# A change to a kernel

A Trainium2 kernel in raw Bass. Each change is traced through the code before it is run; then its result is given, and at the end why.

## The inputs

From the reference program:

~~~python
kernel_name = 'mk_perceiver_d4_seqx_r4_4b2e55'
~~~

The reference program's inputs, by name, type and shape:

~~~text
x: float32 [32, 32, 256]
ctx_768: float32 [32, 257, 192]
mask_BxS2_bk0: bool [32, 257]
mask_BxS_bf1: bool [32, 32]
mask_BxS2_bf1: bool [32, 257]
L0_xattn_ln_x_g: float32 [192]
L0_xattn_ln_x_b: float32 [192]
L0_xattn_ln_l_g: float32 [256]
L0_xattn_ln_l_b: float32 [256]
L0_xattn_qn_g: float32 [64]
L0_xattn_kn_g: float32 [64]
L0_xattn_Wq: float32 [256, 256]
L0_xattn_Wkv: float32 [512, 192]
L0_xattn_Wlkv: float32 [512, 256]
L0_xattn_Wo: float32 [256, 256]
L0_xattn_bo: float32 [256]
L0_attn_P_q: float32 [16, 256, 64]
L0_attn_P_k: float32 [16, 256, 64]
L0_attn_P_v: float32 [16, 256, 64]
L0_attn_P_o: float32 [16, 256, 64]
L0_ffn_gW1: float32 [256, 256]
L0_ffn_gb1: float32 [256]
L0_ffn_gW2: float32 [8, 256]
L0_ffn_gb2: float32 [8]
L0_ffn_eW1: float32 [8, 1024, 256]
L0_ffn_eb1: float32 [8, 1024]
L0_ffn_eW2: float32 [8, 256, 1024]
L0_ffn_eb2: float32 [8, 256]
L1_xattn_Wq: float32 [256, 128]
L1_xattn_Wk: float32 [192, 128]
L1_xattn_Wv: float32 [192, 256]
L1_xattn_W_film_in: float32 [256, 512]
L1_xattn_b_film_in: float32 [512]
L1_xattn_W_film_out: float32 [256, 512]
L1_xattn_b_film_out: float32 [512]
L1_xattn_g_norm_in: float32 [256]
L1_xattn_b_norm_in: float32 [256]
L1_xattn_g_norm_out: float32 [256]
L1_xattn_b_norm_out: float32 [256]
L1_xattn_g_ffn: float32 [256]
L1_xattn_b_ffn: float32 [256]
L1_xattn_W1: float32 [256, 1024]
L1_xattn_b1: float32 [1024]
L1_xattn_W2: float32 [1024, 256]
L1_xattn_b2: float32 [256]
L1_xattn_log_dt: float32 [256]
L1_xattn_A_re: float32 [256, 64]
L1_xattn_A_im: float32 [256, 64]
L1_xattn_C_re: float32 [256, 64]
L1_xattn_C_im: float32 [256, 64]
L1_xattn_D_skip: float32 [256]
L1_xattn_mod_gate: float32 []
L1_attn_W_q: float32 [256, 256]
L1_attn_W_k: float32 [256, 256]
L1_attn_W_v: float32 [256, 256]
L1_attn_W_o: float32 [256, 256]
L1_attn_log_c: float32 []
L1_attn_beta: float32 []
L1_attn_attention_bias: float32 []
L1_ffn_Ws: float32 [256, 8]
L1_ffn_bs: float32 [8]
L1_ffn_Wg: float32 [8, 256, 688]
L1_ffn_Wu: float32 [8, 256, 688]
L1_ffn_Wd: float32 [8, 688, 256]
L2_xattn_Wq: float32 [256, 1024]
L2_xattn_Wk: float32 [192, 1024]
L2_xattn_Wv: float32 [192, 1024]
L2_xattn_Wo: float32 [1024, 256]
L2_xattn_bo: float32 [256]
L2_attn_Wk: float32 [256, 256]
L2_attn_bk: float32 [256]
L2_attn_Wv: float32 [256, 256]
L2_attn_bv: float32 [256]
L2_attn_Wq: float32 [256, 256]
L2_attn_bq: float32 [256]
L2_attn_Wkp: float32 [256, 256]
L2_attn_bkp: float32 [256]
L2_attn_Wqp: float32 [256, 256]
L2_attn_bqp: float32 [256]
L2_attn_phase_scale: float32 [256]
L2_attn_ln_g: float32 [256]
L2_attn_ln_b: float32 [256]
L2_attn_Wo: float32 [256, 256]
L2_attn_bo: float32 [256]
L2_ffn_weight: float32 [256, 256]
L2_ffn_bias: float32 [256]
L3_xattn_Wq: float32 [256, 256]
L3_xattn_bq: float32 [256]
L3_xattn_Wk: float32 [192, 256]
L3_xattn_bk: float32 [256]
L3_xattn_Wv: float32 [192, 256]
L3_xattn_bv: float32 [256]
L3_xattn_Wo: float32 [256, 256]
L3_xattn_bo: float32 [256]
L3_attn_q_c: float32 [64, 256]
L3_attn_beta: float32 [16]
L3_attn_Wq: float32 [256, 256]
L3_attn_bq: float32 [256]
L3_attn_Wk: float32 [256, 256]
L3_attn_bk: float32 [256]
L3_attn_Wv: float32 [256, 256]
L3_attn_bv: float32 [256]
L3_attn_Wo: float32 [256, 256]
L3_attn_bo: float32 [256]
L3_ffn_w_gate: float32 [768, 256]
L3_ffn_w_up: float32 [768, 256]
L3_ffn_w_down: float32 [256, 768]
~~~

## The kernel

This version passes the check below. Parts that the changes do not touch are left out, as marked.

~~~python
from contextlib import ExitStack
import numpy as np
import concourse.bass as bass
from concourse import mybir
F32 = mybir.dt.float32
F32R = mybir.dt.float32r
BF16 = mybir.dt.bfloat16
U8 = mybir.dt.uint8
U32 = mybir.dt.uint32
I32 = mybir.dt.int32
ALU = mybir.AluOpType
ACT = mybir.ActivationFunctionType
AX = mybir.AxisListType.X
P = 128
NB, NS, D = 32, 32, 256
NT = NB * NS
TILES = NT // P
BT = P // NS
DC = D // P
# ... lines 20 to 29 left out
class Queue:
    def __init__(self, name):
        self.name, self.ops, self.sem, self.n, self.seen = name, [], None, 0, {}
# ... lines 33 to 46 left out
        self.ops.append(lambda e, s=self.sem: fn(e).then_inc(s, 1))
# ... lines 48 to 51 left out
    def now(self):
        return (self.sem, self.n) if self.n else None
# ... lines 54 to 58 left out
    def rearrange(self, form, **sizes):
        return Pair(self.high.rearrange(form, **sizes), self.low.rearrange(form, **sizes))
class Slot:
    def __init__(self, t, sem=None):
        self.t, self.free, self.sem, self.n = t, [], sem, 0
class Ring:
    def __init__(self, slots):
        self.slots, self.i = slots, 0
    def next(self):
        self.i += 1
        return self.slots[(self.i - 1) % len(self.slots)]
# ... lines 70 to 81 left out
    at, n = {}, 0
    for name, a in pieces.items():
        at[name] = (a.shape[0], n, n + a.shape[1])
# ... lines 85 to 111 left out
    same = (tok[:, None] // NS == tok[None, :] // NS)
# ... lines 113 to 194 left out
    at, arrays = {}, {}
# ... lines 196 to 214 left out
class Core:
# ... lines 216 to 218 left out
    def __init__(self, nc, ctx, dram, at):
        self.nc, self.ctx, self.dram, self.at = nc, ctx, dram, at
# ... lines 221 to 232 left out
        self.banks = Ring([Slot(ctx.enter_context(nc.psum_tensor(f"bank{i}", [P, HALF], F32))[:, :])
# ... lines 234 to 255 left out
    def begin(self, name, nxt):
# ... lines 257 to 274 left out
        self.next = (nxt, self.areas[1 - area])
        self.block_no += 1
        for b in self.banks.slots:
            b.free = []
    def fence(self):
        now = [q.now() for q in (self.pe, self.dve, self.act, self.pool)]
        for q in (self.pe, self.dve, self.act, self.pool, self.sp):
            q.wait(now)
    def end(self):
        self.ends.append([q.now() for q in (self.pe, self.dve, self.act, self.pool)])
# ... lines 285 to 293 left out
    def tmp(self, cols, rows=P):
        a = self.scratch[:rows, self.used:self.used + cols]
        self.used += cols
        assert self.used <= self.scratch_cols, (self.name, self.used)
        return a
# ... lines 299 to 319 left out
        return self.tt(pair.low, x, pair.high.bitcast(F32), ALU.subtract, d, q=q)
# ... lines 321 to 326 left out
    def copy(self, q, out, in_, *tickets):
        if q is self.act:
            return q(lambda e: e.activation(out, in_, ACT.Copy), *tickets)
        return q(lambda e: e.tensor_copy(out, in_), *tickets)
    def tt(self, out, a, b, op, *tickets, q=None):
        return (q or self.dve)(lambda e: e.tensor_tensor(out, a, b, op), *tickets)
# ... lines 333 to 347 left out
    def af(self, out, in_, func, *tickets, bias=0.0, scale=1.0, accum=None):
        if accum is None:
            return self.act(lambda e: e.activation(out, in_, func, bias=bias, scale=scale), *tickets)
        return self.act(lambda e: e.activation(out, in_, func, bias=bias, scale=scale, accum_out=accum), *tickets)
# ... lines 352 to 380 left out
    def project(self, dst, w, k, src, outs, ready, bias=None, scale=None, func=None):
        done = []
        for o in range(outs):
            for h in range(2):
# ... lines 385 to 389 left out
                if func is not None:
                    d = self.af(dst[:, o, cols], b.t, func, m, bias=bb)
# ... lines 392 to 412 left out
def l1_ffn(c):
# ... lines 414 to 449 left out
    b.free = [cp]
# ... lines 451 to 455 left out
    ex = c.af(wt[:, :, 1], wt[:, :, 1], ACT.Exp, d1)
# ... lines 457 to 466 left out
    gact = Ring([Slot(c.spare(HALF)) for _ in range(4)])
# ... lines 468 to 471 left out
    for e_ in range(E):
        hid_done = [[], []]
        for h in range(2):
            cols = slice(h * HALF, (h + 1) * HALF)
            for f in range(FC):
# ... lines 477 to 482 left out
                a = c.af(g.t[:n], bg.t[:n], ACT.Silu, mg, g.free)
# ... lines 484 to 505 left out
def phase_sin(c, out, y, tmp, shift, ready):
# ... lines 507 to 512 left out
    return c.af(out, out, ACT.Sin, r)
def l2_attn(c):
# ... lines 515 to 517 left out
    key, val, qry, kp, qp, cs, tmp = (big() for _ in range(7))
# ... lines 519 to 546 left out
    for t in range(TILES):
        c.tt(c.X[:, t, :], c.X[:, t, :], c.XN[:, t, :], ALU.add, c.dve.now())
# ... lines 549 to 557 left out
        b.free = [d]
# ... lines 559 to 561 left out
    one, allp = c.tmp(1), c.tmp(1)
# ... lines 563 to 569 left out
    b.free = [m]
# ... lines 571 to 573 left out
def l2_ffn(c):
# ... lines 575 to 600 left out
    res = Ring([Slot((c.tmp(D), c.tmp(D // 2).bitcast(BF16))) for _ in range(2)])
# ... lines 602 to 607 left out
        b.free = [d]
        d = c.copy(c.dve, yb, y, d)
        r.free = [c.tt(c.X[:, t, :], yb, c.X[:, t, :], ALU.add, d)]
def l3_ffn(c):
    H, HC, BLK = 768, 6, 32
    QMAX = 32767.0
    ready, xt = c.enter()
    one = c.const("ones")[:, 0:1]
# ... lines 616 to 671 left out
    sig = Ring([Slot(c.tmp(NT)) for _ in range(1)])
    m = []
    for f in range(HC):
        s = sig.next()
        a = c.af(s.t, gate[:, f], ACT.Sigmoid, g[f], s.free)
# ... lines 677 to 680 left out
        s.free = [a]
# ... lines 682 to 697 left out
def softmax_rows(c, s3, n, ready, normalise=True):
# ... lines 699 to 702 left out
    a = c.af(s3, s3, ACT.Exp, a)
# ... lines 704 to 708 left out
def l0_attn(c):
    H, DK = 16, 64
# ... lines 711 to 717 left out
    slots = Ring([Slot((c.tmp(H * NS), c.tmp(H), c.tmp(H), c.tmp(H))) for _ in range(2)])
    vals = Ring([Slot(c.tmp(H * DK)) for _ in range(2)])
    outs = Ring([Slot(c.tmp(HC * P)) for _ in range(2)])
    own_buf = Slot(c.tmp(H * NS))
    for t in range(TILES):
        sl = slots.next()
# ... lines 724 to 740 left out
        a = c.af(s3, s3, ACT.Exp, a)
# ... lines 742 to 746 left out
        own_buf.free = [a2]
# ... lines 748 to 760 left out
        sl.free = [d]
# ... lines 762 to 771 left out
        v.free = [m]
        c.add_output(o.t.rearrange("p (k n) -> p k n", k=HC), c.wc("wo", HC), HC, od, tiles=[t], cols=slice(0, P))
        o.free = [c.pe.now()]
def l0_ffn(c):
    E, HC = 8, 8
    w1_ring = Ring([Slot(c.tmp(E * DC * P), c.new_sem(f"hidden_weights{i}")) for i in range(2)])
# ... lines 778 to 811 left out
    b.free = [g1, g2, g3]
# ... lines 813 to 815 left out
    for half in range(2):
# ... lines 817 to 826 left out
        for f in range(HC):
# ... lines 828 to 832 left out
            d = c.af(hid[:, f, cols], b.t, ACT.Relu, m)
# ... lines 834 to 839 left out
    w2_ring = Ring([Slot(xs[:, i * HC * HALF:(i + 1) * HC * HALF], c.new_sem(f"output_weights{i}")) for i in range(2)])
    for s in w2_ring.slots:
        s.free = [m]
# ... lines 843 to 859 left out
        s.free = [m]
        if p_ + 2 < E // 2:
            nxt.append(load(w2_ring, c.dram["s_eW2"][p_ + 2]))
def l1_attn(c):
    H, DH, EPS = 16, 16, 1e-5
    NH = TILES * H
    ready, xt = c.enter()
    def softplus(x):
        y, z = c.tmp(1), c.tmp(1)
        a = c.ts(y, x, -1.0, None, ALU.mult, None, c.w_ready)
        a = c.tt(y, y, x, ALU.min, a)
        a = c.af(y, y, ACT.Exp, a)
        a = c.af(y, y, ACT.Ln, a, bias=1.0)
        a2 = c.ts(z, x, 0.0, None, ALU.max, None, c.w_ready)
        return z, c.tt(z, z, y, ALU.add, a, a2)
    cc, a0 = softplus(c.w("logc"))
    bp, a1 = softplus(c.w("beta"))
    rc, irc, edge, negc, twoc, slope, negab = (c.tmp(1) for _ in range(7))
    a = c.af(rc, cc, ACT.Sqrt, a0)
    a = c.recip(rc, a, out=irc)
    consts = [c.ts(edge, irc, EPS, None, ALU.subtract, None, a),
              c.ts(negc, cc, -1.0, None, ALU.mult, None, a0),
              c.ts(twoc, cc, 2.0, None, ALU.mult, None, a0),
              c.ts(slope, bp, irc, -1.0, ALU.mult, ALU.mult, a, a1),
              c.ts(negab, c.w("ab"), -1.0, None, ALU.mult, None, c.w_ready)]
    tok = lambda a: a.rearrange("p (t d) -> p t d", t=TILES)
    heads = lambda a: a.rearrange("p t (h d) -> p (t h) d", h=H)
    qkv, done = [], []
    for n in ("wq", "wk", "wv"):
        dst = tok(c.tmp(TILES * D))
        dd = []
        for t in range(0, TILES, 2):
            b = c.banks.next()
            for j in range(2):
                m = c.mm(b.t[:, j * D:(j + 1) * D],
                         [(c.XT[:, k, (t + j) * P:(t + j + 1) * P], c.wc(n, DC)[:, k]) for k in range(DC)],
                         b.free, xt)
            d = c.copy(c.act if t % 4 else c.dve, dst[:, t:t + 2], b.t, m)
            b.free = [d]
            dd.append(d)
        qkv.append(dst)
        done.append(dd)
    sq = tok(c.tmp(TILES * D))
    def norm2(v, ready):
        n2 = c.tmp(NH)
        a = c.tt(sq, v, v, ALU.mult, ready, c.dve.now())
        return n2, c.reduce(n2, heads(sq), ALU.add, a)
    def exp_factor(n2, ready):
        vn, f = c.tmp(NH), c.tmp(NH)
        a = c.af(vn, n2, ACT.Sqrt, ready)
        a = c.ts(vn, vn, EPS, rc, ALU.max, ALU.mult, a, consts)
        a = c.af(f, vn, ACT.Tanh, a)
        a = c.recip(vn, a)
        return f, c.tt(f, f, vn, ALU.mult, a)
    def log_factor(n2, ready):
        y, z, g = c.tmp(NH), c.tmp(NH), c.tmp(NH)
        a = c.af(y, n2, ACT.Sqrt, ready)
        a = c.ts(y, y, EPS, None, ALU.max, None, a)
        b = c.ts(z, y, edge, rc, ALU.min, ALU.mult, a, consts)
        a = c.ts(y, y, rc, 2.0, ALU.mult, ALU.mult, b)
        a = c.recip(y, a)
        b = c.ts(g, z, -1.0, 1.0, ALU.mult, ALU.add, b)
        b = c.recip(g, b)
        b = c.stt(g, z, 1.0, g, ALU.add, ALU.mult, b)
        b = c.af(g, g, ACT.Ln, b)
        return g, c.tt(g, g, y, ALU.mult, a, b)
    def times(v, f, ready):
        return c.tt(heads(v), heads(v), each(f, DH), ALU.mult, ready)
    def to_ball_and_back(v, ready):
        n2, a = norm2(v, ready)
        f, b = exp_factor(n2, a)
        a = times(v, f, b)
        n2, a = norm2(v, a)
        f, b = log_factor(n2, a)
        return times(v, f, b)
    q, k, v = qkv
    sides = []
    for x, d in ((q, done[0]), (k, done[1])):
        n2, a = norm2(x, d)
        f, a = exp_factor(n2, a)
        a = times(x, f, a)
        n2, b = norm2(x, a)
        sides.append((n2, b, a))
    vdone = to_ball_and_back(v, done[2])
    (xns, xns_ok, q_ok), (_, kb, k_ok) = sides
    onemc = c.tmp(NH)
    om = c.ts(onemc, xns, negc, 1.0, ALU.mult, ALU.add, xns_ok, consts)
    qT = c.XT
    kT = c.XN.rearrange("p t d -> p (t d)").rearrange("p (k n) -> p k n", k=DC)
# ... lines 949 to 966 stand in the diff
            for i in range(DC):
                m1 = c.mm(bxy.t[r, i * D:(i + 1) * D],
                          [(qT[:, i, t * P + s * NS:t * P + (s + 1) * NS], kbd.t[:, i, :, r])], bxy.free, qd, e1)
                m2 = c.mm(by.t[r, i * D:(i + 1) * D], [(c.const("ones")[:, :NS], k2.t[:, i, :, r])], by.free, e2)
        kbd.free, k2.free = [m1, e2], [m2]
        hs = slice(t * H, (t + 1) * H)
        y3 = yns.t.rearrange("p (h n) -> p h n", h=H)
        d3 = dist[:, t].rearrange("p (h n) -> p h n", h=H)
        a = c.copy(c.act, yns.t, by.t, m2, yns.free)
        by.free = [a]
        b = c.stt(dist[:, t], bxy.t, -2.0, yns.t, ALU.mult, ALU.add, m1, a)
        bxy.free = [b]
        b = c.tt(d3, d3, each(xns[:, hs], NS), ALU.add, b)
        a = c.ts(yns.t, yns.t, negc, 1.0, ALU.mult, ALU.add, b)
        a = c.tt(y3, y3, each(onemc[:, hs], NS), ALU.mult, a, om)
        a = c.ts(yns.t, yns.t, EPS, None, ALU.max, None, a)
        a = c.recip(yns.t, a)
        b = c.tt(dist[:, t], dist[:, t], yns.t, ALU.mult, a)
        yns.free = [b]
        dd.append(b)
    u = dist.rearrange("p t n -> p (t n)")
    r2 = c.tmp(TILES * H * NS)
    a = c.ts(u, u, twoc, EPS, ALU.mult, ALU.max, dd)
    a = c.stt(r2, u, 2.0, u, ALU.add, ALU.mult, a)
    a = c.af(r2, r2, ACT.Sqrt, a)
    a = c.tt(u, u, r2, ALU.add, a)
    a = c.af(u, u, ACT.Ln, a, bias=1.0)
    a = c.ts(u, u, slope, negab, ALU.mult, ALU.add, a)
# ... lines 995 to 1011 stand in the diff
        bd.free = [m]
        d = c.copy(c.act, out[:, t], b.t[:, :D], m)
        b.free = [d]
        od.append(d)
    sq = tok(r2[:, :TILES * D])
    a = to_ball_and_back(out, [od, c.dve.now(), m])
    oT = c.XT
    f = c.to_features(out, oT, [a] * TILES)
    c.add_output(oT, c.wc("wo", DC), DC, f)
def l3_attn(c):
    H, DH, C = 16, 16, 64
    HP = H // 2
    ready, xt = c.enter()
    big = lambda: c.tmp(DC * NT).rearrange("p (k n) -> p k n", k=DC)
    xs = c.XN.rearrange("p t d -> p (t d)").rearrange("p (k n) -> p k n", k=DC)
    perm = [c.copy(q, xs[:, k].rearrange("p (b s) -> p b s", b=NB), c.XT[:, k].rearrange("p (s b) -> p b s", b=NB), xt)
            for k, q in ((0, c.dve), (1, c.pool))]
    q3, k3 = big(), big()
    kd = c.project(k3, c.wc("wk", DC), DC, xs, DC, perm, bias=c.w("bk"))
    qd = c.project(q3, c.wc("wq", DC), DC, xs, DC, perm, bias=c.w("bq"))
    temp = c.tmp(DC)
    a = c.af(temp, c.w("beta"), ACT.Exp, c.w_ready, scale=-1.0)
    qd = [c.ts(q3[:, k], q3[:, k], temp[:, k:k + 1], 1.0 / np.sqrt(DH), ALU.mult, ALU.mult, a, qd) for k in range(DC)]
    v3 = c.tmp(TILES * D).rearrange("p (t d) -> p t d", t=TILES)
    vd = []
    for t in range(TILES):
        b = c.banks.next()
        m = c.mm(b.t[:, :D], [(xs[:, k, t * P:(t + 1) * P], c.wc("wv", DC)[:, k]) for k in range(DC)]
                 + [(c.const("ones")[0:1, :P], c.w("bv"))], b.free, perm)
        d = c.copy(c.act, v3[:, t], b.t[:, :D], m)
        b.free = [d]
        vd.append(d)
    cw = c.tmp(HP * NT).rearrange("p (g n) -> p g n", g=HP)
    mx = Ring([Slot(c.tmp(NB // 2)) for _ in range(4)])
    qc = c.w("qc").rearrange("p (k g m) -> p k g m", k=DC, g=HP // DC)
    cd = [[], []]
    for half in range(2):
        for g in range(HP):
            cols = slice(half * HALF, (half + 1) * HALF)
            b = c.banks.next()
            k = g * DC // HP
            m = c.mm(b.t, [(qc[:, k, g % (HP // DC)], k3[:, k, cols])], b.free, kd)
            x = mx.next()
            b3 = b.t.rearrange("p (b s) -> p b s", s=NS)
            a = c.reduce(x.t, b3, ALU.max, m, x.free)
            a = c.tt(cw[:, g, cols].rearrange("p (b s) -> p b s", s=NS), b3, each(x.t, NS), ALU.subtract, a)
            b.free = x.free = [a]
            cd[half].append(c.af(cw[:, g, cols], cw[:, g, cols], ACT.Exp, a))
    HU = H // DC
    ring = lambda n, cols: Ring([Slot(c.tmp(cols)) for _ in range(n)])
    cwTs, rns, scs, wTs = ring(2, HU * C), ring(2, HU * C), ring(3, HU * C), ring(1, HU * C)
    qbds, ams, bms = ring(1, HU * P), ring(2, HU * P), ring(1, HU * P)
    o_ = Slot(c.tmp(D))
    maxima, totals = ring(2, HU), ring(3, HU)
    oT = c.XT
    outd = []
    UNITS = TILES * DC
    of = [{} for _ in range(UNITS)]
    def turn_keys(u):
        t, k = divmod(u, DC)
        cols = slice(t * P, (t + 1) * P)
        of[u]["cwT"] = cwT = cwTs.next()
        b = c.banks.next()
        for g in range(4):
            m = c.transpose(b.t[:, g * P:(g + 1) * P], cw[:, 4 * k + g, cols], b.free, cd[t // 4])
        of[u]["cwT_ok"] = d = c.copy(c.act, cwT.t, b.t, m, cwT.free)
        b.free = [d]
        of[u]["qbd"] = qbd = qbds.next()
        of[u]["qbd_ok"] = c.tt(qbd.t.rearrange("p (h n) -> p h n", h=HU), rows_of(q3[:, k, cols], HU),
                               each(c.const("head16"), P), ALU.mult, qd, qbd.free, q=c.pool)
    def norms(u):
        t, k = divmod(u, DC)
        cols = slice(t * P, (t + 1) * P)
        of[u]["rn"], of[u]["am"] = rn, am = rns.next(), ams.next()
        b = c.banks.next()
        m = c.mm(b.t, [(c.const("causal"), of[u]["cwT"].t)], b.free, of[u]["cwT_ok"])
        of[u]["rn_ok"] = d = c.recip(b.t, m, rn.free, out=rn.t)
        b.free = [d]
        ad = []
        for g in range(2):
            b = c.banks.next()
            m = c.mm(b.t, [(k3[:, k, cols], of[u]["qbd"].t[:, g * HALF:(g + 1) * HALF])], b.free, kd, of[u]["qbd_ok"])
# ... lines 1094 to 1099 left out
    def scores(u):
# ... lines 1101 to 1107 left out
        cwT.free = am.free = [m]
        a = c.tt(s_.t, b.t, rn.t, ALU.mult, m, of[u]["rn_ok"], s_.free)
        b.free = [a]
# ... lines 1111 to 1113 left out
        mx.free = [a]
        of[u]["exp"] = c.af(s3, s3, ACT.Exp, a)
# ... lines 1116 to 1121 left out
        rn.free = [a2]
        of[u]["w_ok"] = c.tt(s3, s3, each(sm.t, C), ALU.mult, a1, a2)
        sm.free = [of[u]["w_ok"]]
# ... lines 1125 to 1131 left out
        b.free = s_.free = [d]
    def pairs(u):
# ... lines 1134 to 1137 left out
        bd = []
        for odd in range(2):
# ... lines 1140 to 1147 left out
            bd.append(d)
        of[u]["wT"].free = [m]
        of[u]["bm_ok"] = bd
# ... lines 1151 to 1158 left out
        bm.free = [m]
        of[u]["o_ok"] = d = c.copy(c.act, o_.t[:, k * P:(k + 1) * P], b.t[:, :P], m, o_.free)
        b.free = [d]
# ... lines 1162 to 1165 left out
        o_.free = [m]
# ... lines 1167 to 1170 left out
        b.free = [d]
# ... lines 1172 to 1189 left out
class Context:
    def __init__(self, c, slots):
        self.c = c
        self.cols = CK + 3 * (DV + 1)
        self.ring = Ring([Slot(c.tmp(self.cols), c.new_sem(f"{c.name}_context{i}")) for i in range(slots)])
        c.sp.wait(c.ends[-1] if c.ends else None)
        self.queue, self.asked = [], 0
        for _ in range(slots):
# ... lines 1198 to 1206 left out
    def next(self):
        return self.queue.pop(0)
# ... lines 1209 to 1225 left out
def exp_keys(c, bank, n, p_slot, stat, m):
    nmax, total = stat.t
    a = c.dve(lambda e: e.tensor_reduce(nmax, bank.t[:, :n], AX.X, ALU.max, negate=True), m, stat.free)
    a = c.af(p_slot.t[:, :n], bank.t[:, :n], ACT.Exp, a, p_slot.free, bias=nmax, accum=total)
    bank.free = [a]
    return a
def divide_keys(c, n, p_slot, stat, ready):
    _, total = stat.t
    a = c.recip(total, ready)
    a = c.ts(p_slot.t[:, :n], p_slot.t[:, :n], total, None, ALU.mult, None, a, q=c.pool)
    stat.free = [a]
    return a
def raw_attention(c, heads, aug_k, aug_v, queries, finish):
# ... lines 1239 to 1242 left out
    values = Ring([Slot(c.part(ctx.cols - CK)) for _ in range(2)])
    probs = Ring([Slot(c.spare(G) if i < 3 else c.tmp(G)) for i in range(2 * R)])
    stats = Ring([Slot((c.tmp(1), c.tmp(1))) for _ in range(2 * R)])
    pts = Ring([Slot([c.part(R * P) for _ in range(3)]) for _ in range(2)])
# ... lines 1247 to 1258 left out
        cx.free = [of[s]["k_ok"], of[s]["v_ok"]]
        ctx.ask()
    def scores(s):
        t, i = divmod(s, BT)
        out = []
        for r in range(R):
            b, p, st = c.banks.next(), probs.next(), stats.next()
            m = c.mm_split(b.t[:, :GE], [
                (q[:rows, i, 4 * r:4 * r + 4].rearrange("p h q -> p (h q)"), keys.t[:rows, c0:c0 + GE])
                for q, rows, c0 in zip(qslot.t, (P, aug_k - P), (CT0, CT1))], b.free, turned[t], of[s]["k_ok"])
            out.append((p, st, exp_keys(c, b, G, p, st, m)))
        qslot.free = keys.free = [m]
# ... lines 1271 to 1281 left out
        for p, _ in of[s]["p"]:
# ... lines 1283 to 1296 left out
        pt.free = v.free = [m]
    turn(0)
    split_keys(0)
    for s in range(NB + 3):
# ... lines 1301 to 1308 left out
        if s >= 3 and (s - 3) % BT == BT - 1:
            t = (s - 3) // BT
            finish(t, pc.t[0], pc.t[1], sums[t])
            pc.free = [c.pe.now()]
# ... lines 1313 to 1316 left out
def l2_xattn(c):
    H, DK = 16, 64
# ... lines 1319 to 1347 left out
        qt.free = [m]
        return done
    def finish(t, pa, pb, pr):
# ... lines 1351 to 1362 left out
        ot.free = [c.pe.now()]
    raw_attention(c, H, DV, DV, queries, finish)
def l3_xattn(c):
    H, DK = 16, 16
# ... lines 1367 to 1369 left out
    qd = c.project(q3, c.wc("wq", DC), DC, c.XT, DC, xt, bias=c.w("bq"))
    qd = [c.ts(q3[:, k], q3[:, k], DK ** -0.5, None, ALU.mult, None, qd) for k in range(DC)]
    wk = c.w("wk").rearrange("p (h f) -> p h f", h=H)
    wv = [c.w(n).rearrange("p (h f) -> p h f", h=H) for n in ("wv0", "wv1")]
    def queries(t, slot):
        return head_queries(c, lambda h: wk[:, h], H, DV + 1, lambda h: q3[:, h // 8], slice(t * P, (t + 1) * P),
                            None, qd, slot)
    def finish(t, pa, pb, pr):
# ... lines 1378 to 1383 left out
        b.free = [d]
        c.add_output(ot.t, c.wc("wo", DC), DC, [d, ready], c.w("bo"), tiles=[t], cols=slice(0, P))
        ot.free = [c.pe.now()]
# ... lines 1387 to 1402 left out
def l0_xattn(c):
    H, DK, RMS_EPS = 4, 64, 1e-8
# ... lines 1405 to 1409 left out
    tmp = c.tmp(TILES * D).rearrange("p (t d) -> p t d", t=TILES)
# ... lines 1411 to 1416 left out
    qd = []
    for t in range(0, TILES, 2):
# ... lines 1419 to 1423 left out
        b.free = [d]
        qd.append(d)
# ... lines 1426 to 1432 left out
    a = c.tt(c.XN, q, q, ALU.mult, qd)
# ... lines 1434 to 1438 left out
    qd = c.to_features(q, qT, [a] * TILES)
    z = c.pool(lambda e: e.memset(qbd, 0.0))
    q5 = qbd.rearrange("p (k b h q) -> p k b h q", k=DC, b=NB, h=H)
    bd = []
    for k in range(DC):
        for odd in range(2):
            r = slice(odd * DK, odd * DK + DK)
            bd.append(c.copy(c.dve if odd else c.act, q5[r, k, :, 2 * k + odd],
                             qT[r, k].rearrange("p (b q) -> p b q", b=NB), qd, z))
# ... lines 1448 to 1462 left out
    b.free = [l1, l2]
    xn = Ring([Slot((c.tmp(2 * DV).rearrange("p (k d) -> p k d", k=2), c.tmp(24))) for _ in range(2)])
    xnT = Ring([Slot((c.tmp(2 * P), c.tmp(2 * P))) for _ in range(2)])
    k3 = Ring([Slot(c.tmp(3 * D)) for _ in range(2)])
    v3 = Ring([Slot(c.tmp(3 * D)) for _ in range(3)])
    sq = Slot((c.tmp(3 * D), c.tmp(3 * H)))
    kT = Ring([Slot(c.tmp(DC * KEYS).rearrange("p (k n) -> p k n", k=DC)) for _ in range(2)])
    probs = Ring([Slot(c.tmp(KEYS)) for _ in range(2)])
    stats = Ring([Slot((c.tmp(1), c.tmp(1))) for _ in range(2)])
    pts = Ring([Slot(c.tmp(3 * P)) for _ in range(2)])
    ot = Slot(c.tmp(DC * P).rearrange("p (k n) -> p k n", k=DC))
    for s in k3.slots:
        s.free = [c.pool(lambda e, s=s: e.memset(s.t, 0.0))]
    every, sums = c.banks, c.banks.slots[6:]
    c.banks = Ring(every.slots[:6])
# ... lines 1478 to 1497 left out
        cx.free = [nd]
# ... lines 1499 to 1502 left out
        x, _ = xs.t
# ... lines 1504 to 1507 left out
        xs.free = [m]
# ... lines 1509 to 1511 left out
        b.free = [d1, d2]
        of[s]["xt_ok"] = [d1, d2]
    def keys_values(s):
        xt = of[s]["xt"]
        of[s]["k"], of[s]["v"] = ks, vs = k3.next(), v3.next()
        kd, vd = [], []
        for i in range(3):
# ... lines 1519 to 1529 left out
            kd.append(c.copy(e, ks.t[:n, i * D:(i + 1) * D], b.t[:n, :D], m, ks.free))
            vd.append(c.copy(e, vs.t[:n, i * D:(i + 1) * D], b.t[:n, D:], m, vs.free))
            b.free = [kd[-1], vd[-1]]
        xt.free = [m]
        of[s]["squares"] = c.af(sq.t[0], ks.t, ACT.Square, kd, sq.free)
# ... lines 1535 to 1545 left out
        sq.free = [a]
# ... lines 1547 to 1559 left out
        ks.free = [m]
        of[s]["kt_ok"] = td
    def scores(s):
# ... lines 1563 to 1566 left out
        m = c.mm(b.t[:, :KEYS], [(pick(c, s), mask)] + [(q4[:, k, s], kt.t[:, k]) for k in range(DC)],
                 b.free, bd, of[s]["kt_ok"], mask_ok)
        kt.free = [m]
# ... lines 1570 to 1576 left out
        p.free = [m]
        d1 = c.copy(c.act, pt.t[:, :2 * P], b.t[:, :2 * P], m, pt.free)
        d2 = c.copy(c.act, pt.t[:L3, 2 * P:], b.t[:L3, 2 * P:3 * P], m, pt.free)
        b.free = [d1, d2]
        of[s]["pt_ok"] = [d1, d2]
    def products(s):
# ... lines 1583 to 1590 left out
        vs.free = pt.free = [m]
        if i == BT - 1:
# ... lines 1593 to 1602 left out
            ot.free = [c.pe.now()]
# ... lines 1604 to 1626 left out
def l1_xattn(c):
    H, DH, TOP = 4, 32, 32
# ... lines 1629 to 1640 left out
    qd = []
    for h in range(2):
# ... lines 1643 to 1645 left out
        b.free = [d]
        qd.append(d)
    wk = c.w("wk0").rearrange("p (h f) -> p h f", h=H)
    ctx = Context(c, 5)
    qslots = Ring([Slot((c.tmp(BT * P).rearrange("p (s h q) -> p s h q", s=BT, h=H),
                         c.tmp(BT * P).rearrange("p (s h q) -> p s h q", s=BT, h=H))) for _ in range(2)])
    works = Ring([Slot((c.tmp(G), c.tmp(8), c.tmp(1), c.tmp(1))) for _ in range(4)])
    probs = Ring([Slot(c.tmp(G)) for _ in range(4)])
    pts = Ring([Slot(c.tmp(3 * P)) for _ in range(2)])
# ... lines 1655 to 1657 left out
    def turn(t):
        slot = qslots.next()
        turned[t] = slot, head_queries(c, lambda h: wk[:, h], H, DV, lambda h: q3, slice(t * P, (t + 1) * P),
                                       None, qd, slot)
    def scores(s):
# ... lines 1663 to 1667 left out
        work, top, nmax, total = w.t
# ... lines 1669 to 1671 left out
        slot.free = [m]
        a = c.copy(c.act, work, b.t[:, :G], m, w.free)
        for r in range(TOP // 8):
            x = c.dve(lambda e: e.max(top, work), a)
            if r == 0:
                n = c.ts(nmax, top[:, 0:1], -1.0, None, ALU.mult, None, x)
            a = c.dve(lambda e: e.match_replace(work, top, work, TAKEN), x, n)
        x = c.af(p.t, b.t[:, :G], ACT.Exp, n, p.free, bias=nmax)
        b.free = [x]
        a = c.dve(lambda e: e.scalar_tensor_tensor(out=p.t, in0=work, scalar=TAKEN, in1=p.t, op0=ALU.is_equal,
# ... lines 1682 to 1685 left out
        w.free = [a]
# ... lines 1687 to 1694 left out
        p.free = [m]
        d1 = c.copy(c.act, pt.t[:, :2 * P], b.t[:, :2 * P], m, pt.free)
        d2 = c.copy(c.act, pt.t[:1, 2 * P:], b.t[:1, 2 * P:3 * P], m, pt.free)
        b.free = [d1, d2]
        of[s] = cx, pt, d1, d2
    def products(s):
# ... lines 1701 to 1711 left out
        b.free = [d]
        pt.free = cx.free = [m]
        ctx.ask()
        if i == BT - 1:
# ... lines 1716 to 1722 left out
            d = c.af(ct3[:, :, t * P:(t + 1) * P], b.t[:, :D].rearrange("p (k n) -> p k n", k=DC), ACT.Copy, m,
# ... lines 1724 to 1785 left out
        b.free = [d]
# ... lines 1787 to 1792 left out
def s4d_kernel(c, w_of, tmp, ready):
# ... lines 1794 to 1797 left out
    a0 = c.af(dt, w_of("logdt"), ACT.Exp, ready)
# ... lines 1799 to 1803 left out
    r = c.af(th, a, ACT.Tanh, r1, scale=0.5)
# ... lines 1805 to 1841 left out
    for k in range(DC):
        for n0 in range(0, N, NQ):
            ak, wk, drk, dik = (q[:, k * N + n0:k * N + n0 + NQ] for q in (a, w, dr, di))
            y = c.tt(v(mag), each(ak, NS), rows_of(c.const("pos"), NQ), ALU.mult, x)
            y = c.af(mag, mag, ACT.Exp, y)
# ... lines 1847 to 1861 left out
def build(nc, dram, out, at, only=None):
# ... lines 1863 to 1901 left out
    at, arrays = host_layout(inputs)
# ... lines 1903 to 1911 left out
~~~

## The check

Each version is built for the chip and then run in the instruction-level simulator with its race detector on. The run must end, and the outputs must be finite and agree with the reference within bounds. A version can fail by a data race, a semaphore race, a deadlock, NaN or inf, wrong values, a read of memory that it has not written, or a refusal by the build. The simulator fills memory that was never written with NaN and refuses most reads of bytes that still belong to an earlier tile.

## Change 1, to the kernel above

~~~diff
--- before.py
+++ after.py
@@ -949,18 +949,19 @@
     qd = c.to_features(q, qT, [[q_ok, m]] * TILES)
     kd = c.to_features(k, kT, [[k_ok, xt]] * TILES)
     work = q.rearrange("p t d -> p (t d)"), k.rearrange("p t d -> p (t d)")
-    kbd = Slot(work[0].rearrange("p (k h n) -> p k h n", k=DC, h=8))
-    kbd.free = [qd]
-    k2 = Slot(work[1].rearrange("p (k h n) -> p k h n", k=DC, h=8))
-    k2.free = [kd]
+    kbds = Ring([Slot(w.rearrange("p (k h n) -> p k h n", k=DC, h=8)) for w in (work[0], c.tmp(TILES * D))])
+    kbds.slots[0].free = [qd]
+    k2s = Ring([Slot(w.rearrange("p (k h n) -> p k h n", k=DC, h=8)) for w in (work[1], c.tmp(TILES * D))])
+    k2s.slots[0].free = [kd]
     dist = c.tmp(TILES * H * NS).rearrange("p (t n) -> p t n", t=TILES)
-    yns = Slot(c.tmp(H * NS))
+    ynss = Ring([Slot(c.tmp(H * NS)) for _ in range(2)])
     dd = []
     for t in range(TILES):
+        kbd, k2, yns = kbds.next(), k2s.next(), ynss.next()
         for i in range(DC):
             e1 = c.tt(kbd.t[:, i], rows_of(kT[:, i, t * P:(t + 1) * P], 8), each(c.const("head16"), P),
                       ALU.mult, kd, kbd.free)
-        e2 = c.tt(k2.t, kbd.t, kbd.t, ALU.mult, e1, k2.free)
+        e2 = c.af(k2.t, kbd.t, ACT.Square, e1, k2.free)
         bxy, by = c.banks.next(), c.banks.next()
         for s in range(BT):
             r = slice(s * NS, (s + 1) * NS)
@@ -995,17 +996,20 @@
     u3 = u.rearrange("p (m n) -> p m n", n=NS)
     a, _ = softmax_rows(c, u3, NS, a)
     wt = r2
-    z = c.pool(lambda e: e.memset(q.rearrange("p t d -> p (t d)"), 0.0), kbd.free)
-    bd = Slot(q.rearrange("p t d -> p (t d)").rearrange("p (h m) -> p h m", h=H))
+    bds = Ring([Slot(s.t.rearrange("p k h n -> p (k h n)").rearrange("p (h m) -> p h m", h=H)) for s in kbds.slots])
+    for old, s in zip(kbds.slots, bds.slots):
+        s.free = [c.pool(lambda e, s=s: e.memset(s.t, 0.0), old.free)]
     out = sq
     od = []
     for t in range(TILES):
         w = wt[:, t * H * NS:(t + 1) * H * NS]
         x = c.dve(lambda e, t=t, w=w: e.transpose(w, dist[:, t]), a)
         w3 = w.rearrange("p (h m) -> p h m", h=H)
+        bd, x2 = bds.next(), []
         for s in range(BT):
             r = slice(s * NS, (s + 1) * NS)
-            x2 = c.copy(c.dve, bd.t[r, :, r], w3[r], x, bd.free, z)
+            x2.append(c.copy((c.dve, c.act, c.dve, c.pool)[s], bd.t[r, :, r], w3[r], x, bd.free,
+                             c.pool.now() if s == 3 else None))
         b = c.banks.next()
         for h in range(H):
             m = c.mm(b.t[:, h * DH:(h + 1) * DH], [(bd.t[:, h], v[:, t, h * DH:(h + 1) * DH])], b.free, x2, vdone)
~~~

### Trace

1. The diff in order.
 - Hunk 1a: `kbd`, `k2` and `yns` become two-slot rings `kbds`, `k2s`, `ynss`. Slot 0 of the first two stays on `q` and `k`; slot 1 is new `c.tmp` scratch.
 - Hunk 1b: the loop takes one slot of each ring per tile.
 - Hunk 1c: the square `e2` moves from the Vector queue to an ACT `Square`.
 - Hunk 2a: `bd` becomes the ring `bds` over the storage of `kbds`, each slot zeroed by a Pool memset waiting on `old.free`.
 - Hunk 2b: the four diagonal copies are spread over DVE, ACT, DVE, Pool, and `x2` becomes a list.

2. Shapes. TILES=8, D=256, DC=2, so `c.tmp(TILES * D)` is 2048 fp32 columns. `(k h n)` with k=2, h=8 gives n=128, matching `rows_of(..., 8)` over 128 columns. The flattening "p k h n -> p (k h n)" is of contiguous columns. Splitting it with h=16 gives m=128, so `bd.t[:, h]` is [128,128]. The shapes agree.

3. Is each slot free before `e1` writes it? At t=0, slot 0 is `q`, with `free=[qd]`; `qd` comes from the feature transposes, and its DVE tickets come after the earlier DVE work on `q`. At t=1, slot 1 is fresh scratch, so an empty list is right within the block. At t=2, slot 0 holds `[m1, e2]` from t=0, set by `kbd.free, k2.free = [m1, e2], [m2]` on that tile's own objects. `m1` is the last matmul (s=3, i=1), and matmuls complete in program order by the Trainium skill's TensorE page, so it covers the other seven. At t=7, slot 1 waits on t=5. `e2`, now an ACT reader of `kbd`, is in the same list.

4. `e2` on ACT reads `kbd.t` after `e1`. Only the i=1 ticket is kept. Both writes are DVE instructions counted on one queue semaphore, and the Trainium skill describes the Vector engine as strict FIFO, so that count includes i=0. Does ACT overwrite `k` too early at t=0? `k2` slot 0 waits on `kd`, and `norm2(k)` reads `k` on DVE after `k_ok`. The ticket `e1` is a later count on the DVE semaphore, so it comes after that read. This place is ordered through `e1`.

5. Readers of `k2`: `m2` waits `e2`, now an ACT ticket, passed to every `c.mm` of `k2`. ACT at t=2 waits `k2.free=[m2]` of t=0. The operand is SBUF to SBUF, fp32, with three free dimensions, and the function is a plain square. `c.af(..., ACT.Square, ...)` occurs in the cross-attention as well with the same default bias. Values do not change beyond rounding.

6. `yns`: t=0 ACT copies `by` into slot 0, waiting `m2` and `yns.free`; DVE then reads and rewrites it in a chain of tickets, ending `yns.free=[b]`. At t=2 ACT waits on that `b`. PSUM: `bxy` and `by` are freed by `[b]` and `[a]` as before, and the next tiles take further banks with their own free lists. `by` is read by ACT only after `m2`, the last write to that bank; `bxy` is read by DVE after `m1`.

7. The memsets. `zip(kbds.slots, bds.slots)` pairs slot 0 with the free list of t=6 and slot 1 with that of t=7, both `[m1, e2]`. Writers and readers of that storage are DVE `e1` (ahead of `m1`), PE and ACT, all covered. The lambda binds `s=s`. Pool writing SBUF is legal.

8. The copies, t=0: slot 0, `bd.free` = first memset's ticket. s=0 and s=2 on DVE, s=1 on ACT, s=3 on Pool each wait `x` and that ticket. Pool also waits `c.pool.now()`, the second memset, so the skill's warning that consecutive Pool instructions do not order the cores is met by a semaphore. t=1: slot 1 waits the second memset. t=2: slot 0 waits `[m]` of t=0, and that matmul followed the memset through `x2`. t=7 waits t=5's `m`. Each copy writes the same diagonal blocks, so the off-diagonal zeros stay. None is an argument already admitted elsewhere, since `now()` can itself return None inside a ticket list.

9. `m` receives `x2` as a list of four tickets inside the tickets; nested lists such as `[[q_ok, m]] * TILES` are used already. Without all four, ACT or Pool data could be missed; the list holds all four.

10. `w3` lies in `r2`, which is now read by ACT and Pool. Who overwrites it? Tile t's transpose writes only its own 512 columns. Later `sq = tok(r2[:, :TILES * D])` is written by DVE after `[od, c.dve.now(), m]`; `od` follows each tile's `m`, which follows all four copies. The early read of `w3` on ACT and Pool waits `x`, the transpose itself.

11. Deadlock? Within a tile, the order is DVE, ACT, PE, ACT, DVE with no wait on a later instruction. ACT issues `e2` before the `by` copy in each tile, and `e2` needs only `e1` and older tickets. Pool's self wait is for an already issued count. No cycle.

12. Space. Growth is 2048+2048+512 = 4608 columns, 18 KiB per partition. Printed allocations in this block: 11 small, 6144 for q, k, v, 2048 `sq`, 512 and 512 for q and k factors, 896 for v, 128 `onemc`, 4096 slot 1s, 4096 `dist`, 1024 `ynss`, 4096 `r2`, 896 at the end: about 24,460 columns, plus whatever `softmax_rows` takes. `assert self.used <= self.scratch_cols` decides, and the value of `scratch_cols` is in a left-out line. The latent `l3_attn` prints about 22,900, so the limit is at least that; whether it exceeds 24,500 is not shown.

13. Weighing. The riskiest new access is the ACT square into `k`, closed by `e1` in its wait list; the Pool copy is closed by `bd.free` and `c.pool.now()`. Every traced order holds. The one open item is the scratch assertion, which no printed line shows violated. The forecast is a pass, with a build refusal for space as the main alternative.

Verdict before the run: it passes the check (chance of passing: 76 in 100).

### Result

The version passed the check.

## Why change 1 passed

A near version failed with a data race:

~~~text
RaceCondition: Serialization hazard (Pool instruction with Q7 core 6 writing SBUF partitions 96-111 then Pool instruction with Q7 core 0 writing SBUF partitions 96-111): the earlier instruction is Pool instruction #167 and engine Pool is only synchronized with Pool instructions through #166 when the current instruction issues; two Q7 cores both reading, or both writing, the same 16 SBUF partitions at the same time can corrupt data and hang the Pool engine (seen on trn2 hardware). Make the Pool engine wait for the earlier instruction's completion before it issues the current one.
Earlier instruction:
[cut]
~~~

From that version to this one:

~~~diff
--- before.py
+++ after.py
@@ -1009,5 +1009,6 @@
         for s in range(BT):
             r = slice(s * NS, (s + 1) * NS)
-            x2.append(c.copy((c.dve, c.act, c.dve, c.pool)[s], bd.t[r, :, r], w3[r], x, bd.free))
+            x2.append(c.copy((c.dve, c.act, c.dve, c.pool)[s], bd.t[r, :, r], w3[r], x, bd.free,
+                             c.pool.now() if s == 3 else None))
         b = c.banks.next()
         for h in range(H):
~~~

The version was most easily broken at the Pool copy, `s == 3`. Pool first issues two memsets over all 128 partitions, one per slot of `bds`; in them core 6 writes partitions 96-111. The copy's operand `bd.t[r, :, r]` starts at partition 96, so core 0 writes 96-111. At t=0 `bd.free` holds only slot 0's memset, so apart from `c.pool.now()` nothing makes Pool wait for slot 1's memset, which writes the same partitions in other columns.

The near version lacked only `c.pool.now() if s == 3 else None`. Its message fits: the earlier instruction is #167 and Pool is synchronized through #166. Likely #166 is slot 0's memset, #167 slot 1's and the later instruction the t=0 copy; the message names none of them. In this version `c.pool.now()` is the second memset's ticket at t=0, and from t=1 the previous Pool copy's.

The deciding rule is the message's: two cores writing the same 16 partitions at once, even in different bytes. The GPSIMD page warns of a read of another core's writes, and that consecutive Pool instructions are no barrier. The remaining reuse is held by ticket lists, such as `old.free` and the four-ticket `x2`.

On a chip. No chip run of this version is shown, and a pass in the simulator leaves that open.

The trace in hindsight. Step 8 decided it: it saw that at t=0 the Pool copy also waits for the second memset through `c.pool.now()`. It gave the reason only as the cores not being ordered, without deriving that core 6 and core 0 both write partitions 96-111 in different columns; the near run shows that case. The counts hold: 4608 columns of growth, 24,459 for the block without `softmax_rows`, 22,890 for `l3_attn`. Step 12 left `scratch_cols` open, in a left-out line; the pass settles that the assertion holds. Steps 2, 3 and 4 also lean on left-out helpers, `rows_of` and `to_features`. Step 13 ranked the ACT square above the Pool copy, whereas the near run broke at the Pool copy.

To carry over. When work moves to Pool on an operand starting at another partition than earlier Pool instructions, check that Pool waits for every earlier Pool instruction whose cores touch those partitions, even if the bytes are disjoint.
